# A change to a kernel

A Trainium2 kernel in raw Bass. Each change is traced through the code before it is run; then its result is given, and at the end why.

## The inputs

From the reference program:

~~~python
kernel_name = 'mk_gnn_ffn_d4_gnn_r16_832aa2'
~~~

The reference program's inputs, by name, type and shape:

~~~text
x: float32 [3125, 256]
src: int32 [50000]
dst: int32 [50000]
edge_type_16: int32 [50000]
edge_weight1: float32 [50000, 1]
L0_gnn_W1_l: float32 [256, 256]
L0_gnn_b1: float32 [256]
L0_gnn_W1_r: float32 [256, 256]
L0_gnn_W2_l: float32 [256, 256]
L0_gnn_b2: float32 [256]
L0_gnn_W2_r: float32 [256, 256]
L0_ffn_gamma: float32 [256]
L0_ffn_beta: float32 [256]
L0_ffn_Wr: float32 [256, 8]
L0_ffn_br: float32 [8]
L0_ffn_W1: float32 [8, 256, 512]
L0_ffn_b1: float32 [8, 512]
L0_ffn_W2: float32 [8, 512, 256]
L0_ffn_b2: float32 [8, 256]
L1_gnn_weight: float32 [8, 256, 256]
L1_gnn_w_comp: float32 [16, 8]
L1_gnn_h_bias: float32 [256]
L1_gnn_loop_weight: float32 [256, 256]
L1_ffn_gate_w: float32 [256, 8]
L1_ffn_gate_b: float32 [8]
L1_ffn_w1: float32 [8, 256, 1024]
L1_ffn_b1: float32 [8, 1024]
L1_ffn_w2: float32 [8, 1024, 256]
L1_ffn_b2: float32 [8, 256]
L2_gnn_W: float32 [256, 256]
L2_gnn_att: float32 [4, 128]
L2_ffn_Wg: float32 [256, 8]
L2_ffn_bg: float32 [8]
L2_ffn_W1: float32 [8, 256, 512]
L2_ffn_b1: float32 [8, 512]
L2_ffn_W2: float32 [8, 512, 256]
L2_ffn_b2: float32 [8, 256]
L3_gnn_W1: float32 [256, 256]
L3_gnn_al1: float32 [4, 64]
L3_gnn_ar1: float32 [4, 64]
L3_gnn_b1: float32 [256]
L3_gnn_W2: float32 [256, 256]
L3_gnn_al2: float32 [4, 64]
L3_gnn_ar2: float32 [4, 64]
L3_gnn_b2: float32 [256]
L3_ffn_sW1: float32 [256, 256]
L3_ffn_sb1: float32 [256]
L3_ffn_sW2: float32 [256, 128]
L3_ffn_sb2: float32 [128]
L3_ffn_sW3: float32 [128, 256]
L3_ffn_sb3: float32 [256]
L3_ffn_eW1: float32 [4, 256, 128]
L3_ffn_eb1: float32 [4, 128]
L3_ffn_eW2: float32 [4, 128, 64]
L3_ffn_eb2: float32 [4, 64]
L3_ffn_eW3: float32 [4, 64, 256]
L3_ffn_eb3: float32 [4, 256]
L3_ffn_gW: float32 [256, 4]
L3_ffn_gb: float32 [4]
~~~

## The kernel

This version passes the check below. Parts that the changes do not touch are left out, as marked.

~~~python
from contextlib import ExitStack
import concourse.bass as bass
from concourse import mybir
F32 = mybir.dt.float32
BF16 = mybir.dt.bfloat16
I32 = mybir.dt.int32
ALU = mybir.AluOpType
ACT = mybir.ActivationFunctionType
AX = mybir.AxisListType.X
P = 128
N = 3125
NT = -(-N // P)
NP = NT * P
TAIL = N - (NT - 1) * P
D = 256
KD = D // P
E = 50000
EP, EC = 125, 400
GS = 256
GC = GS // P
NG = (E - NT) // GS + NT
R = 16
NB = 8
HEADS = 4
HC = D // HEADS
TW = D + HEADS
U = 5
NI = NT // U
RING = 4
EPS = 1e-5
FAR = -1.0e30
FLT_MAX = 3.4028234663852886e38
assert EP * EC == E and NT % U == 0 and NG % RING == 0
class Stage:
    def __init__(self, nc, name):
        self.nc, self.name, self.sems, self.ctx = nc, name, [], ExitStack()
    def sb(self, name, shape, dt=F32):
        return self.ctx.enter_context(self.nc.sbuf_tensor(f"{self.name}_{name}", shape, dt))
    def ps(self, name, shape, dt=F32):
        return self.ctx.enter_context(self.nc.psum_tensor(f"{self.name}_{name}", shape, dt))
    def sem(self, name):
        self.sems.append(self.nc.alloc_semaphore(f"{self.name}_{name}"))
        return self.sems[-1]
    def block(self):
        return self.blocks.enter_context(self.nc.Block())
    def __enter__(self):
        self.blocks = ExitStack()
        return self
    def __exit__(self, *failed):
        self.blocks.close()
        self.nc.clear_and_free_semaphores(self.sems)
        self.nc.all_engine_barrier()
        self.ctx.close()
class Own:
    def __init__(self, eng, sem):
        self.eng, self.sem, self.total, self.base, self.n = eng, sem, 0, 0, 0
    def loop(self, i, per):
        self.total += self.n
        self.n, self.base, self.per = 0, self.total + i * per, per
    def end(self, count):
        assert self.n == self.per, (self.n, self.per)
        self.total += count * self.per
        self.base, self.n = self.total, 0
    def step(self, ins):
        ins.then_inc(self.sem, 1)
        self.n += 1
        self.eng.wait_ge(self.sem, self.base + self.n)
# ... lines 68 to 72 left out
    m.slots = nc.dram_tensor("slots", (NG * GS, 4), I32).ap()
# ... lines 74 to 87 left out
        hot = st.sb("hot", [EP, EC, NT])
# ... lines 89 to 106 left out
        block = st.block()
# ... lines 108 to 196 left out
        block = st.block()
# ... lines 198 to 214 left out
def norm(nc, m, name, source, table=None, scale_shift=None):
# ... lines 216 to 223 left out
        block = st.block()
# ... lines 225 to 266 left out
def over_tiles(nc, m, name, sources, weights, width, bias, epilogue, prologue=None, per=(1, 1), XT=None,
               transposed=(), store=None, scalar_step=None, extra=None):
    S = len(sources)
    K = S * KD
    with Stage(nc, name) as st:
        rows = st.sb("rows", [P, U, S * D])
# ... lines 273 to 275 left out
        turned = st.ps("turned", [P, 2, 512])
        total = st.ps("total", [P, 2, 512])
        own, loaded, rows_in, turned_in, cols_in, total_in, taken = (
            st.sem(n) for n in ("own", "loaded", "rows_in", "turned_in", "cols_in", "total_in", "taken"))
# ... lines 280 to 283 left out
        st.post, st.posted, st.stored = post, posted, stored
        block = st.block()
# ... lines 286 to 350 left out
        def _(pe):
# ... lines 352 to 357 left out
            def product(t, s):
# ... lines 359 to 379 left out
def flat(buf, t):
    return buf[:, bass.ds(t, 1), :].rearrange("p a d -> p (a d)")
# ... lines 382 to 385 left out
def over_edges(nc, m, name, table, column, weighted=False):
    width = D if weighted else TW
    with Stage(nc, name) as st:
        slot = st.sb("slot", [P, RING, GC, 4], I32)
        got = st.sb("got", [P, RING, GC, TW])
        hot = st.sb("hot", [P, RING, GC, P])
        agg = st.ps("agg", [P, RING, 512])
        slot_in = [st.sem(f"slot_in{s}") for s in range(RING)]
        rows_in = [st.sem(f"rows_in{s}") for s in range(RING)]
        own, hot_in, summed, added, turn, cleared = (st.sem(n) for n in ("own", "hot_in", "summed", "added", "turn", "cleared"))
        block = st.block()
        @block.sync
        def _(sp):
            slots = m.slots.rearrange("(c p) w -> p c w", p=P)
# ... lines 400 to 404 left out
        def _(gp):
            gp.wait_ge(cleared, 1)
            with gp.Fori(0, NG // RING) as i:
                for s in range(RING):
                    gp.wait_ge(slot_in[s], i * 16 + 16)
                    gp.sem_inc(turn)
                    for k in range(GC):
                        gp.indirect_dma_start(out=got[:, s, k, 0:D], out_offset=None, in_=table,
                                              in_offset=bass.IndirectOffsetOnAxis(ap=slot[:, s, k, column:column + 1], axis=0)
                                              ).then_inc(rows_in[s], 16)
        @block.vector
        def _(v):
# ... lines 417 to 421 left out
            with v.Fori(0, NG // RING) as i:
                window = []
# ... lines 424 to 475 left out
def gates(nc, m, name, experts, kind):
    with Stage(nc, name) as st:
        shape = [P, NT, experts]
        iota = st.sb("iota", [P, experts])
# ... lines 480 to 482 left out
        own, counted, asked, raised = (st.sem(n) for n in ("own", "counted", "asked", "raised"))
        block = st.block()
# ... lines 485 to 490 left out
        def _(v):
            me = Own(v, own)
            def spread(ap):
                return ap.unsqueeze(2).broadcast_to(shape)
            def exp():
                v.sem_inc(asked)
                asks[0] += 1
                v.wait_ge(raised, asks[0])
# ... lines 499 to 537 left out
def add_biases(nc, m, name, biases, gated=None):
    count = sum(b.shape[0] for b in biases)
    with Stage(nc, name) as st:
        b = st.sb("b", [count, D])
        gate = st.sb("gate", [P, U, count])
        turned = st.ps("turned", [P, U, P])
        total = st.ps("total", [P, U, 512])
        cold = st.sb("cold", [count, U, P])
        own, loaded, gate_in, turned_in, cold_in, total_in = (
            st.sem(n) for n in ("own", "loaded", "gate_in", "turned_in", "cold_in", "total_in"))
        block = st.block()
        @block.sync
        def _(sp):
            at = 0
# ... lines 552 to 580 left out
def bias_columns(nc, m, name, vectors, out):
    count = sum(x.shape[0] * x.shape[1] // P for x in vectors)
    with Stage(nc, name) as st:
        rows = st.sb("rows", [count, P])
        turned = st.ps("turned", [P, count])
        loaded, turned_in, copied = st.sem("loaded"), st.sem("turned_in"), st.sem("copied")
        block = st.block()
        @block.sync
        def _(sp):
            at = 0
# ... lines 591 to 603 left out
def experts_over_all(nc, m, name, w1, w2):
    count, _, H = w1.shape
    MB = H // P
    WIDE = U * P
    HALF = WIDE // 2
# ... lines 609 to 611 left out
    with Stage(nc, name) as st:
# ... lines 613 to 621 left out
        block = st.block()
# ... lines 623 to 631 left out
        def _(pe):
            def first(i, n):
# ... lines 634 to 636 left out
                for q in range(MB * 2):
                    mb, half = divmod(q, 2)
                    c = (i * UNITS + n) * MB * 2 + q
                    at = sp * WIDE + half * HALF
# ... lines 641 to 662 left out
        def _(a):
            a.sem_inc(act_in, HB)
            a.sem_inc(out_in, 2 * U)
            with a.Fori(0, count // RINGE) as i:
                for n in range(UNITS):
# ... lines 668 to 672 left out
                    for q in range(MB * 2):
                        mb, half = divmod(q, 2)
                        a.wait_ge(hid_in, (i * UNITS + n) * MB * 2 + q + 1)
                        nc.scalar.activation(act[:, n % 2, mb, half * HALF:(half + 1) * HALF], hid[:, q % HB, 0:HALF], ACT.Gelu,
                                             bias=b1s[:, n // NI, mb:mb + 1]).then_inc(act_in, 1)
# ... lines 678 to 693 left out
def relations(nc, m, name, bases, comp, table):
    PAIRS = R // 2
    BANKS = 4
    with Stage(nc, name) as st:
# ... lines 698 to 700 left out
        rows = st.sb("rows", [P, U, D])
        cols = st.sb("cols", [P, U, KD, P])
        outs = st.sb("outs", [P, U, R, D])
        turned = st.ps("turned", [P, 2, 512])
        total = st.ps("total", [P, BANKS, 512])
        own, loaded, mixed, rows_in, turned_in, cols_in, total_in, by_act, by_dve = (
            st.sem(n) for n in ("own", "loaded", "mixed", "rows_in", "turned_in", "cols_in", "total_in", "by_act", "by_dve"))
        outs_free, stored = st.sem("outs_free"), [st.sem(f"stored{s}") for s in range(U)]
        block = st.block()
# ... lines 710 to 750 left out
        def _(a):
            with a.Fori(0, NI) as i:
# ... lines 753 to 756 left out
                for s in range(U):
# ... lines 758 to 761 left out
                    for j in range(0, PAIRS, 2):
                        a.wait_ge(total_in, t * PAIRS + j + 1)
                        nc.scalar.copy(outs[:, s, 2 * j:2 * j + 2, :].rearrange("p r d -> p (r d)"), total[:, j % BANKS, :]).then_inc(by_act, 1)
        @block.tensor
        def _(pe):
            pe.wait_ge(mixed, 1)
            def turn(t, s):
                pe.wait_ge(rows_in, t + 1)
# ... lines 770 to 773 left out
                ins.then_inc(turned_in, 1)
            def product(t, s):
# ... lines 776 to 796 left out
        me.step(v.scalar_tensor_tensor(out=flat(m.X, t), in0=tmp[:, s, :], scalar=0.0, in1=flat(m.X, t), op0=ALU.max, op1=ALU.add))
    return epilogue
def take_places(nc, m, name, capacity, room):
    EX = 8
    with Stage(nc, name) as st:
        shape = [P, NT, EX]
        hot, ahead, excl = (st.sb(n, shape) for n in ("hot", "ahead", "excl"))
        zeros = st.sb("zeros", [P, NT])
        iota_e, node = st.sb("iota_e", [P, EX]), st.sb("node", [P, NT])
        pos, expert, kept, lost, rowf, spare = (st.sb(n, [P, NT]) for n in ("pos", "expert", "kept", "lost", "rowf", "spare"))
        sums = st.ps("sums", [P, 2, 512])
        own, counted, asked, summed = (st.sem(n) for n in ("own", "counted", "asked", "summed"))
        block = st.block()
# ... lines 810 to 816 left out
        def _(pe):
            pe.wait_ge(asked, 1)
            nc.tensor.matmul(sums[:, 0, 0:NT * EX], m.earlier[:, :], hot[:, :, :].rearrange("p t e -> p (t e)"), start=True, stop=True)
            nc.tensor.matmul(sums[:, 1, 0:NT * EX], m.ones[:, :], hot[:, :, :].rearrange("p t e -> p (t e)"), start=True, stop=True).then_inc(summed, 1)
# ... lines 821 to 853 left out
def clear_rows(nc, name, table, count):
    with Stage(nc, name) as st:
        per = count // P
        zeros = st.sb("zeros", [P, per * D])
        made, out = st.sem("made"), st.sem("out")
        block = st.block()
# ... lines 860 to 863 left out
        def _(sp):
            sp.wait_ge(made, 1)
            sp.dma_start(table[0:count, :].rearrange("(p t) d -> p (t d)", p=P), zeros[:, :]).then_inc(out, 16)
            sp.wait_ge(out, 16)
def experts_with_room(nc, m, name, taken_rows, made_rows, w1, w2, b2, room):
    count, _, H = w1.shape
    MB = H // P
    RT = room // P
    B = 2
    HB, YB = 3, 2
    with Stage(nc, name) as st:
        rows = st.sb("rows", [P, B, RT, D])
# ... lines 876 to 882 left out
        turned = st.ps("turned", [P, KD, 512])
        hid = st.ps("hid", [P, HB, 512])
        out = st.ps("out", [P, YB, 512])
        w_in = [st.sem(f"w_in{u}") for u in range(B)]
        stored = [st.sem(f"stored{u}") for u in range(B)]
        own, outs_free, done, turned_in, cols_in, hid_in, act_in, out_in, out_taken = (
            st.sem(n) for n in ("own", "outs_free", "done", "turned_in", "cols_in", "hid_in", "act_in", "out_in", "out_taken"))
        block = st.block()
        @block.sync
        def _(sp):
            def load(e, u):
                sp.wait_ge(done, e + 1)
                sp.dma_start(rows[:, u, :, :], taken_rows[bass.ds(e * room, room), :].rearrange("(t p) d -> p t d", p=P)).then_inc(w_in[u], 16)
                sp.dma_start(w1s[:, u, :, :], w1[bass.ds(e, 1)].rearrange("a (k p) h -> p (a k) h", p=P)).then_inc(w_in[u], 16)
                sp.dma_start(w2s[:, u, :, :], w2[bass.ds(e, 1)].rearrange("a (k p) d -> p (a k) d", p=P)).then_inc(w_in[u], 16)
                sp.dma_start(b2s[:, u, :], b2[bass.ds(e, 1), :]).then_inc(w_in[u], 16)
# ... lines 899 to 902 left out
        def _(gp):
            with gp.Fori(0, count // B) as i:
                for u in range(B):
                    e = i * B + u
                    gp.wait_ge(out_taken, YB + e * RT + RT)
                    gp.dma_start(made_rows[bass.ds(e * room, room), :].rearrange("(t p) d -> p t d", p=P), outs[:, u, :, :]).then_inc(stored[u], 16)
# ... lines 909 to 911 left out
        def _(pe):
            with pe.Fori(0, count // B) as i:
                for u in range(B):
# ... lines 915 to 919 left out
                    ins.then_inc(turned_in, 1)
# ... lines 921 to 935 left out
        def _(a):
            a.sem_inc(act_in, HB - 1)
            with a.Fori(0, count // B) as i:
                for u in range(B):
                    e = i * B + u
                    nc.scalar.copy(b1s[:, u, :], m.B1[:, bass.ds(e * MB, MB)]).then_inc(own, 1)
                    a.wait_ge(own, e + 1)
                    a.wait_ge(turned_in, e + 1)
                    nc.scalar.copy(cols[:, u, :, :].rearrange("p k n -> p (k n)"), turned[:, :, 0:room].rearrange("p k n -> p (k n)")).then_inc(cols_in, 1)
                    for mb in range(MB):
                        a.wait_ge(hid_in, e * MB + mb + 1)
                        nc.scalar.activation(act[:, u, mb, :], hid[:, mb % HB, 0:room], ACT.Relu, bias=b1s[:, u, mb:mb + 1]).then_inc(act_in, 1)
        @block.vector
        def _(v):
            v.sem_inc(out_taken, YB)
            v.sem_inc(done, B)
            v.sem_inc(outs_free, B)
            with v.Fori(0, count // B) as i:
                for u in range(B):
                    v.wait_ge(outs_free, i * B + u + 1)
                    for j in range(RT):
                        v.wait_ge(out_in, (i * B + u) * RT + j + 1)
                        v.tensor_copy(outs[:, u, j, :], out[:, j % YB, 0:D]).then_inc(out_taken, 1)
                    v.sem_inc(done)
def gather_back(nc, m, name, rows):
    LIMIT = 10000.0
    with Stage(nc, name) as st:
        idx = st.sb("idx", [P, U], I32)
        got = st.sb("got", [P, U, D])
        val, mask, low = st.sb("val", [P, U, D]), st.sb("mask", [P, U, D]), st.sb("low", [P, U, D])
        own, staged, got_in, turn = (st.sem(n) for n in ("own", "staged", "got_in", "turn"))
        block = st.block()
        @block.gpsimd
        def _(gp):
            with gp.Fori(0, NI) as i:
                gp.wait_ge(staged, i + 1)
                gp.sem_inc(turn)
                for s in range(U):
                    gp.indirect_dma_start(out=got[:, s, :], out_offset=None, in_=rows,
                                          in_offset=bass.IndirectOffsetOnAxis(ap=idx[:, s:s + 1], axis=0)).then_inc(got_in, 16)
        @block.vector
        def _(v):
            me = Own(v, own)
            with v.Fori(0, NI) as i:
                v.tensor_copy(idx[:, :], m.GET[:, bass.ds(i * U, U)]).then_inc(staged, 1)
# ... lines 981 to 988 left out
                me.step(v.tensor_tensor(mask[:, :, :], got[:, :, :], mask[:, :, :], ALU.subtract))
                me.step(v.tensor_tensor(got[:, :, :], mask[:, :, :], mask[:, :, :], ALU.mult))
                me.step(v.tensor_scalar(got[:, :, :], got[:, :, :], -1.0, 1.0, ALU.mult, ALU.add))
                me.step(v.tensor_tensor(low[:, :, :], low[:, :, :], got[:, :, :], ALU.mult))
                me.step(v.scalar_tensor_tensor(out=low[:, :, :], in0=mask[:, :, :], scalar=LIMIT, in1=low[:, :, :], op0=ALU.mult, op1=ALU.add))
                x = m.X[:, bass.ds(i * U, U), :]
                me.step(v.tensor_tensor(x, x, low[:, :, :], ALU.add))
            me.end(NI)
class Spread:
    def __init__(self, st, vectors):
        self.vectors = vectors
        self.tile = st.sb("spread", [P, len(vectors), D])
        self.loaded = st.sem("spread_in")
    def load(self, dma):
        for k, vector in enumerate(self.vectors):
            out = self.tile[:, k, :]
            if len(vector.shape) == 2:
                out = out.rearrange("p (h c) -> p h c", h=HEADS)
            dma.dma_start(out, vector.partition_broadcast(P)).then_inc(self.loaded, 16)
    def wait(self, eng):
        eng.wait_ge(self.loaded, 16 * len(self.vectors))
def heads(buf, t):
    return buf[:, bass.ds(t, 1), :].rearrange("p a (h c) -> p (a h) c", h=HEADS)
def attention_terms(nc, m, name, weight, transposed, to_source, to_destination):
    kept = {}
    def extra(st):
        kept["spread"] = Spread(st, [to_source, to_destination])
        kept["product"] = st.sb("product", [P, HEADS, HC])
        return kept["spread"]
    def prologue(v, me):
        kept["spread"].wait(v)
        me.step(v.memset(m.STATE[:, :, :], FAR))
    def epilogue(v, me, t, s, total):
        here = bass.ds(t, 1)
        rows = heads(m.AGG, t)
        product = kept["product"][:, :, :]
        spread = kept["spread"].tile
        me.step(v.tensor_copy(rows[:, :, 0:HC], total.rearrange("p (h c) -> p h c", h=HEADS)))
# ... lines 1027 to 1204 stand in the diff
        weight, inverse = st.sb("weight", [P, NT, HEADS]), st.sb("inverse", [P, NT, HEADS])
        empty = st.sb("empty", [P, NT, HEADS])
        value = st.sb("value", [P, NT, D])
        low = st.sb("low", [P, 2, U, D])
        own, low_in, exp_in = st.sem("own"), st.sem("low_in"), st.sem("exp_in")
        block = st.block()
        @block.sync
        def _(sp):
            if spread:
                spread.load(sp)
        @block.vector
        def _(v):
            me = Own(v, own)
            sums_of_weights = m.AGG[:, :, :].rearrange("p t (h c) -> p t h c", h=HEADS)[:, :, :, HC]
            if bias is None:
                me.step(v.tensor_scalar(weight[:, :, :], sums_of_weights, 1e-16, None, ALU.add))
            else:
                me.step(v.tensor_scalar(empty[:, :, :], sums_of_weights, 0.0, None, ALU.is_le))
                me.step(v.tensor_tensor(weight[:, :, :], sums_of_weights, empty[:, :, :], ALU.add))
                spread.wait(v)
            me.step(v.reciprocal(inverse[:, :, :], weight[:, :, :]))
            def before(g):
                part = slice(g * U, (g + 1) * U)
                here = value[:, part, :]
                for t in range(g * U, (g + 1) * U):
                    ins = v.tensor_tensor(value[:, t, :].rearrange("p (h c) -> p h c", h=HEADS),
                                          m.AGG[:, t, :].rearrange("p (h c) -> p h c", h=HEADS)[:, :, 0:HC],
                                          inverse[:, t, :].unsqueeze(2).broadcast_to([P, HEADS, HC]), ALU.mult)
                me.step(ins)
                if residual is not None:
                    me.step(v.tensor_tensor(here, here, residual[:, part, :], ALU.add))
                if bias is not None:
                    me.step(v.tensor_tensor(here, here, spread.tile[:, 0:1, :].broadcast_to([P, U, D]), ALU.add))
                v.tensor_scalar(low[:, g % 2, :, :], here, 0.0, None, ALU.min).then_inc(low_in, 1)
            def after(g):
                part = slice(g * U, (g + 1) * U)
                here = value[:, part, :]
                v.wait_ge(exp_in, g + 1)
                me.step(v.scalar_tensor_tensor(out=here, in0=here, scalar=0.0, in1=low[:, g % 2, :, :], op0=ALU.max, op1=ALU.add))
                if add_to:
                    me.step(v.scalar_tensor_tensor(out=out[:, part, :], in0=here, scalar=-1.0, in1=out[:, part, :], op0=ALU.add, op1=ALU.add))
                else:
                    me.step(v.tensor_scalar(out[:, part, :], here, -1.0, None, ALU.add))
            for g in range(NI):
                before(g)
                if g:
                    after(g - 1)
            after(NI - 1)
        @block.scalar
        def _(a):
            for g in range(NI):
                a.wait_ge(low_in, g + 1)
                nc.scalar.activation(low[:, g % 2, :, :], low[:, g % 2, :, :], ACT.Exp).then_inc(exp_in, 1)
def store_rows(nc, name, rows, table):
    with Stage(nc, name) as st:
        out = st.sem("out")
        block = st.block()
        @block.sync
        def _(sp):
            sp.dma_start(table.rearrange("(t p) d -> p t d", p=P), rows[:, :, :]).then_inc(out, 16)
            sp.wait_ge(out, 16)
# ... lines 1266 to 1272 stand in the diff
        attention_out(nc, m, name + "_out", out, add_to, bias=bias, residual=residual)
def small_networks(nc, m, name, nets):
    WIDE = U * P
    HALF = WIDE // 2
    HB, YB = 4, 3
    with Stage(nc, name) as st:
        loaded = st.sem("loaded")
        tiles = []
        for j, (w1, w2, w3, _, _) in enumerate(nets):
            h1, h2 = w1.shape[1], w2.shape[1]
            tiles.append((st.sb(f"w1_{j}", [P, KD, h1]), st.sb(f"w2_{j}", [P, h1 // P, h2]), st.sb(f"w3_{j}", [h2, D]), h1 // P, h2))
        act1 = st.sb("act1", [P, 2, 2, WIDE])
        act2 = st.sb("act2", [P, 2, WIDE])
        hid = st.ps("hid", [P, HB, 512])
        out = st.ps("out", [P, YB, 512])
        hid_in, act_in, out_in, out_taken = (st.sem(n) for n in ("hid_in", "act_in", "out_in", "out_taken"))
        J = len(nets)
        units = [(j, layer, mb, half) for j in range(J) for layer in (1, 2)
                 for mb in range(tiles[j][3] if layer == 1 else 1) for half in range(2)]
        UN = len(units)
        ends = {(j, layer): max(n for n, u in enumerate(units) if u[:2] == (j, layer)) + 1 for j in range(J) for layer in (1, 2)}
        block = st.block()
# ... lines 1295 to 1301 left out
        def _(pe):
            pe.wait_ge(loaded, 48 * J)
            def hidden(i, n):
# ... lines 1305 to 1308 left out
                if layer == 1:
                    for k in range(KD):
                        ins = nc.tensor.matmul(bank, t1[:, k, mb * P:(mb + 1) * P], m.XT[:, k, bass.ds(i * WIDE + half * HALF, HALF)],
# ... lines 1312 to 1333 left out
        def _(a):
            a.sem_inc(act_in, HB - 2)
            a.sem_inc(out_in, 2 * U)
            with a.Fori(0, NI) as i:
                for n, (j, layer, mb, half) in enumerate(units):
                    h2 = tiles[j][4]
                    a.wait_ge(hid_in, i * UN + n + 1)
                    if layer == 1:
                        nc.scalar.activation(act1[:, j % 2, mb, half * HALF:(half + 1) * HALF], hid[:, n % HB, 0:HALF], ACT.Relu,
                                             bias=m.B1[:, nets[j][3] + mb:nets[j][3] + mb + 1]).then_inc(act_in, 1)
                    else:
                        a.wait_ge(out_in, 2 * U + (i * J + j - 1) * U if not (j == 0) else (i * J + 1) * U)
                        nc.scalar.activation(act2[0:h2, j % 2, half * HALF:(half + 1) * HALF], hid[0:h2, n % HB, 0:HALF], ACT.Relu,
                                             bias=m.B1[0:h2, nets[j][4]:nets[j][4] + 1]).then_inc(act_in, 1)
        @block.vector
        def _(v):
            v.sem_inc(out_taken, YB)
            with v.Fori(0, NI) as i:
                for j in range(J):
                    for s in range(U):
# ... lines 1354 to 1357 left out
                        v.scalar_tensor_tensor(out=x, in0=out[:, (j * U + s) % YB, 0:D], scalar=m.GATE[:, bass.ds(t, 1), j:j + 1].rearrange("p a d -> p (a d)"),
                                               in1=x, op0=ALU.mult, op1=ALU.add).then_inc(out_taken, 1)
def whole_gate(nc, m, name, column):
    with Stage(nc, name) as st:
        block = st.block()
# ... lines 1363 to 1365 left out
def narrow_columns(nc, m, name, vectors, out, at):
    count, width = vectors.shape
    with Stage(nc, name) as st:
        rows = st.sb("rows", [count, width])
        turned = st.ps("turned", [width, count])
        loaded, turned_in = st.sem("loaded"), st.sem("turned_in")
        block = st.block()
        @block.sync
        def _(sp):
            sp.dma_start(rows[:, :], vectors).then_inc(loaded, 16)
        @block.tensor
        def _(pe):
            pe.wait_ge(loaded, 16)
            nc.tensor.transpose(turned[:, :], rows[:, :], m.ident[0:count, 0:count]).then_inc(turned_in, 1)
        @block.vector
        def _(v):
            v.wait_ge(turned_in, 1)
            v.tensor_copy(out[0:width, at:at + count], turned[:, :])
class Memory:
    def __init__(self, nc, ctx):
        def sb(name, shape, dt=F32):
            return ctx.enter_context(nc.sbuf_tensor(name, shape, dt))
        self.X = sb("X", [P, NT, D])
        self.XN = sb("XN", [P, NT, D])
        self.window = sb("window", [1, NG], I32)
        self.ident = sb("ident", [P, P])
        self.earlier = sb("earlier", [P, P])
        self.ones = sb("ones", [P, P])
        self.iota = sb("iota", [P, P])
# ... lines 1395 to 1397 left out
    def buffer(self, ctx, name, shape, dt=F32):
        self.uses += 1
        return ctx.enter_context(self.nc.sbuf_tensor(f"{name}_{self.uses}", shape, dt))
# ... lines 1401 to 1417 left out
def capacity_layer(nc, m, name, a):
# ... lines 1419 to 1421 left out
    taken = nc.dram_tensor("taken_rows", (EX * room + NP, D), F32).ap()
# ... lines 1423 to 1463 left out
def program(nc, a, out):
    with ExitStack() as ctx:
        m = Memory(nc, ctx)
        rows = nc.dram_tensor("rows_table", (NP, D), F32).ap()
# ... lines 1468 to 1497 left out
        for k, (out_, add_to, residual) in enumerate(((m.XN, False, None), (m.X, True, m.XN))):
            n = str(k + 1)
            attention_layer(nc, m, "gat" + n, wide, a["L3_gnn_W" + n], False, a["L3_gnn_al" + n], a["L3_gnn_ar" + n],
                            out_, add_to, bias=a["L3_gnn_b" + n], residual=residual)
        small_layer(nc, m, "ffn3", a)
        with Stage(nc, "end") as st:
            stored = st.sem("stored")
# ... lines 1505 to 1524 left out
~~~

## The check

Each version is built for the chip and then run in the instruction-level simulator with its race detector on. The run must end, and the outputs must be finite and agree with the reference within bounds. A version can fail by a data race, a semaphore race, a deadlock, NaN or inf, wrong values, a read of memory that it has not written, or a refusal by the build. The simulator fills memory that was never written with NaN and refuses most reads of bytes that still belong to an earlier tile.

## Change 1, to the kernel above

~~~diff
--- before.py
+++ after.py
@@ -1027,178 +1027,229 @@
         me.step(v.tensor_tensor(product, rows[:, :, 0:HC], spread[:, 0, :].rearrange("p (h c) -> p h c", h=HEADS), ALU.mult))
         me.step(v.tensor_reduce(rows[:, :, HC], product, AX, ALU.add))
         me.step(v.tensor_tensor(product, rows[:, :, 0:HC], spread[:, 1, :].rearrange("p (h c) -> p h c", h=HEADS), ALU.mult))
-        me.step(v.tensor_reduce(m.STATE[:, here, HEADS:2 * HEADS].rearrange("p a d -> p (a d)"), product, AX, ALU.add))
+        me.step(v.tensor_reduce(m.STATE[:, here, 0:HEADS].rearrange("p a d -> p (a d)"), product, AX, ALU.add))
     over_tiles(nc, m, name, [from_xn(m)], [weight], D, None, epilogue, prologue=prologue, per=(1, 5),
                transposed=(0,) if transposed else (), extra=extra)
 def attention_over_edges(nc, m, name, table):
-    STATE = 3 * HEADS
     HW = HC + 1
-    with Stage(nc, name) as st:
-        slot = st.sb("slot", [P, RING, GC, 4], I32)
-        got = st.sb("got", [P, RING, GC, TW])
-        hot = st.sb("hot", [P, RING, GC, P])
-        cold = st.sb("cold", [P, RING, GC, P])
-        away = st.sb("away", [P, RING, GC * P])
-        spare = st.sb("spare", [P, HEADS, GC * P])
-        now = st.sb("now", [P, RING, STATE])
-        shift = st.sb("shift", [P, RING, HEADS])
-        raised = st.sb("raised", [P, RING, HEADS])
-        drop = st.sb("drop", [P, RING, HEADS])
-        factor = st.sb("factor", [P, RING, HEADS])
-        score = st.sb("score", [P, RING, GC, HEADS])
-        score2 = st.sb("score2", [P, RING, GC, HEADS])
+    B, Q = 5, 4
+    G, C = B * Q, B * GC
+    with Stage(nc, name) as st:
+        slot = st.sb("slot", [P, Q, C, 4], I32)
+        got = st.sb("got", [P, Q, C, TW])
+        hot = st.sb("hot", [P, Q, C, P])
+        cold = st.sb("cold", [P, 2, C, P])
+        away = st.sb("away", [P, 2, B, GC * P])
+        spare = st.sb("spare", [P, 2, HEADS, GC * P])
+        most = st.sb("most", [P, 2, B, HEADS])
+        now = st.sb("now", [P, 2, B, 2 * HEADS])
+        before = st.sb("before", [P, 2, B, HEADS])
+        drop = st.sb("drop", [P, 2, B, HEADS])
+        factor = st.sb("factor", [P, 2, B, HEADS])
+        score = st.sb("score", [P, 2, C, HEADS])
+        score2 = st.sb("score2", [P, 2, C, HEADS])
         far = st.sb("far", [P, 1])
         turned = st.ps("turned", [P, 512])
         lines = st.ps("lines", [P, 2, HEADS, GC * P])
         found_bank = st.ps("found", [P, 512])
-        found = found_bank[:, 0:RING * GC * 2 * HEADS].rearrange("p (s k j) -> p s k j", s=RING, k=GC)
+        found = found_bank[:, 0:C * 2 * HEADS].rearrange("p (k j) -> p k j", k=C)
         agg = st.ps("agg", [P, 2, 512])
-        slot_in = [st.sem(f"slot_in{s}") for s in range(RING)]
-        rows_in = [st.sem(f"rows_in{s}") for s in range(RING)]
+        slot_in = [st.sem(f"slot_in{q}") for q in range(Q)]
+        rows_in = [st.sem(f"rows_in{q}") for q in range(Q)]
         own, hot_in, summed, added, turn, cleared, turned_in, away_in = (
             st.sem(n) for n in ("own", "hot_in", "summed", "added", "turn", "cleared", "turned_in", "away_in"))
-        lines_in, raised_in, factor_in, found_in, scored, exps, scaled = (
-            st.sem(n) for n in ("lines_in", "raised_in", "factor_in", "found_in", "scored", "exps", "scaled"))
-        block = st.block()
+        lines_in, maxed, raised_in, factor_in, found_in, scored, exps, scaled = (
+            st.sem(n) for n in ("lines_in", "maxed", "raised_in", "factor_in", "found_in", "scored", "exps", "scaled"))
+        block = st.block()
+        def terms(q):
+            return got[:, q, :, :].rearrange("p k (h c) -> p k h c", h=HEADS)[:, :, :, HC]
         @block.sync
         def _(sp):
             slots = m.slots.rearrange("(c p) w -> p c w", p=P)
-            with sp.Fori(0, NG // RING) as i:
-                for s in range(RING):
-                    sp.wait_ge(added, i * RING + s + 1)
-                    sp.dma_start(slot[:, s, :, :], slots[:, bass.ds((i * RING + s) * GC, GC), :]).then_inc(slot_in[s], 16)
+            with sp.Fori(0, NG // G) as i:
+                for q in range(Q):
+                    sp.wait_ge(added, i * G + (q + 1) * B)
+                    sp.dma_start(slot[:, q, :, :], slots[:, bass.ds((i * Q + q) * C, C), :]).then_inc(slot_in[q], 16)
         @block.gpsimd
         def _(gp):
-            with gp.Fori(0, NG // RING) as i:
-                for s in range(RING):
-                    gp.wait_ge(slot_in[s], i * 16 + 16)
+            with gp.Fori(0, NG // G) as i:
+                for q in range(Q):
+                    gp.wait_ge(slot_in[q], i * 16 + 16)
                     gp.sem_inc(turn)
-                    for k in range(GC):
-                        gp.indirect_dma_start(out=got[:, s, k, :], out_offset=None, in_=table,
-                                              in_offset=bass.IndirectOffsetOnAxis(ap=slot[:, s, k, 0:1], axis=0)
-                                              ).then_inc(rows_in[s], 16)
+                    for k in range(C):
+                        gp.indirect_dma_start(out=got[:, q, k, :], out_offset=None, in_=table,
+                                              in_offset=bass.IndirectOffsetOnAxis(ap=slot[:, q, k, 0:1], axis=0)
+                                              ).then_inc(rows_in[q], 16)
         @block.vector
         def _(v):
             me = Own(v, own)
             me.step(v.memset(m.AGG[:, :, :], 0.0))
             me.step(v.memset(far[:, :], FAR))
             v.sem_inc(cleared)
-            v.sem_inc(added, RING)
-            with v.Fori(0, NG // RING) as i:
-                me.loop(i, RING * 11)
-                window = []
-                for s in range(RING):
-                    v.wait_ge(slot_in[s], i * 16 + 16)
-                    for k in range(GC):
-                        ins = v.tensor_scalar(hot[:, s, k, :], m.iota[:, :], slot[:, s, k, 2:3].bitcast(F32), None, ALU.is_equal)
-                    ins.then_inc(hot_in, 1)
-                    window.append(v.value_load(m.window[0:1, bass.ds(i * RING + s, 1)], min_val=0, max_val=NT - 1))
-                def raise_shift(s):
-                    g = i * RING + s
-                    cur = now[:, s, :]
-                    state = flat(m.STATE, window[s])
-                    me.step(v.tensor_copy(cur, state))
+            v.sem_inc(added, G)
+            v.sem_inc(maxed, 2)
+            with v.Fori(0, NG // G) as i:
+                me.loop(i, Q * (8 + 2 * B))
+                windows = {}
+                def make_hot(q):
+                    v.wait_ge(slot_in[q], i * 16 + 16)
+                    places = slot[:, q, :, 2:3].bitcast(F32)
+                    v.tensor_tensor(hot[:, q, :, :], m.iota[:, :].unsqueeze(1).broadcast_to([P, C, P]),
+                                    places.broadcast_to([P, C, P]), ALU.is_equal).then_inc(hot_in, 1)
+                    windows[q] = [v.value_load(m.window[0:1, bass.ds(i * G + q * B + s, 1)], min_val=0, max_val=NT - 1) for s in range(B)]
+                def largest(q, s):
+                    g = i * G + q * B + s
+                    w = (q * B + s) % 2
                     v.wait_ge(lines_in, g + 1)
                     v.wait_ge(away_in, g + 1)
+                    v.wait_ge(maxed, g + 1)
                     v.sem_inc(turn)
                     for h in range(HEADS):
-                        ins = v.tensor_tensor_reduce(out=spare[:, h, :], in0=away[:, s, :], in1=lines[:, s % 2, h, :], scale=1.0,
-                                                     scalar=cur[:, h:h + 1], op0=ALU.add, op1=ALU.max, accum_out=raised[:, s, h:h + 1])
+                        ins = v.tensor_tensor_reduce(out=spare[:, w, h, :], in0=away[:, q % 2, s, :], in1=lines[:, w, h, :], scale=1.0,
+                                                     scalar=FAR, op0=ALU.add, op1=ALU.max, accum_out=most[:, q % 2, s, h:h + 1])
+                    ins.then_inc(maxed, 1)
+                def raise_shifts(q):
+                    v.wait_ge(maxed, i * G + (q + 1) * B + 2)
+                    u = q % 2
+                    for s in range(B):
+                        ins = v.tensor_tensor(most[:, u, s, :], most[:, u, s, :], flat(m.STATE, windows[q][s])[:, 0:HEADS], ALU.add)
                     me.step(ins)
-                    me.step(v.tensor_tensor(shift[:, s, :], raised[:, s, :], cur[:, HEADS:2 * HEADS], ALU.add))
-                    me.step(v.scalar_tensor_tensor(out=shift[:, s, :], in0=shift[:, s, :], scalar=0.2, in1=shift[:, s, :], op0=ALU.mult, op1=ALU.max))
-                    v.tensor_copy(cur[:, 0:HEADS], raised[:, s, :])
-                    me.step(v.tensor_tensor(drop[:, s, :], cur[:, 2 * HEADS:STATE], shift[:, s, :], ALU.subtract))
-                    me.step(v.tensor_copy(cur[:, 2 * HEADS:STATE], shift[:, s, :]))
+                    me.step(v.scalar_tensor_tensor(out=most[:, u, :, :], in0=most[:, u, :, :], scalar=0.2, in1=most[:, u, :, :], op0=ALU.mult, op1=ALU.max))
+                    states = [flat(m.STATE, w) for w in windows[q]]
+                    def keep(s):
+                        return v.tensor_scalar(before[:, u, s, :], states[s][:, HEADS:2 * HEADS], 1.0, None, ALU.mult)
+                    me.step(keep(0))
+                    for s in range(B):
+                        shifts = states[s][:, HEADS:2 * HEADS]
+                        me.step(v.tensor_tensor(shifts, shifts, most[:, u, s, :], ALU.max))
+                        ins = v.tensor_scalar(now[:, u, s, :], states[s], 1.0, None, ALU.mult)
+                        if s + 1 < B:
+                            ins = keep(s + 1)
+                        me.step(ins)
                     v.sem_inc(raised_in)
-                    me.step(v.tensor_copy(state, cur))
-                def scores(s):
-                    g = i * RING + s
-                    v.wait_ge(found_in, g + 1)
-                    z = found[:, s, :, :]
-                    terms = got[:, s, :, :].rearrange("p k (h c) -> p k h c", h=HEADS)[:, :, :, HC]
-                    me.step(v.tensor_tensor(score[:, s, :, :], terms, z[:, :, 0:HEADS], ALU.add))
-                    me.step(v.scalar_tensor_tensor(out=score2[:, s, :, :], in0=score[:, s, :, :], scalar=0.2,
-                                                   in1=score[:, s, :, :], op0=ALU.mult, op1=ALU.max))
-                    me.step(v.tensor_tensor(score[:, s, :, :], score2[:, s, :, :], z[:, :, HEADS:2 * HEADS], ALU.subtract))
-                    me.step(v.tensor_scalar(score2[:, s, :, :], score[:, s, :, :], 0.0, None, ALU.min))
+                    me.step(v.tensor_tensor(drop[:, u, :, :], before[:, u, :, :], now[:, u, :, HEADS:2 * HEADS], ALU.subtract))
+                    v.sem_inc(raised_in)
+                def scores(q):
+                    v.wait_ge(found_in, i * Q + q + 1)
+                    u = q % 2
+                    me.step(v.tensor_tensor(score[:, u, :, :], terms(q), found[:, :, 0:HEADS], ALU.add))
+                    me.step(v.scalar_tensor_tensor(out=score2[:, u, :, :], in0=score[:, u, :, :], scalar=0.2,
+                                                   in1=score[:, u, :, :], op0=ALU.mult, op1=ALU.max))
+                    me.step(v.tensor_tensor(score[:, u, :, :], score2[:, u, :, :], found[:, :, HEADS:2 * HEADS], ALU.subtract))
+                    me.step(v.tensor_scalar(score2[:, u, :, :], score[:, u, :, :], 0.0, None, ALU.min))
                     v.sem_inc(scored)
-                def scale(s):
-                    v.wait_ge(exps, i * RING + s + 1)
-                    rows = got[:, s, :, :].rearrange("p k (h c) -> p (k h) c", h=HEADS)
-                    v.tensor_tensor(rows[:, :, 0:HC], rows[:, :, 0:HC], rows[:, :, HC:HW].broadcast_to([P, GC * HEADS, HC]), ALU.mult).then_inc(scaled, 1)
-                def add(s):
-                    g = i * RING + s
+                def scale(q):
+                    v.wait_ge(exps, i * Q + q + 1)
+                    for s in range(B):
+                        rows = got[:, q, s * GC:(s + 1) * GC, :].rearrange("p k (h c) -> p (k h) c", h=HEADS)
+                        v.tensor_tensor(rows[:, :, 0:HC], rows[:, :, 0:HC], rows[:, :, HC:HW].broadcast_to([P, GC * HEADS, HC]), ALU.mult).then_inc(scaled, 1)
+                def add(q, s):
+                    g = i * G + q * B + s
+                    if s == 0:
+                        v.wait_ge(factor_in, i * Q + q + 1)
                     v.wait_ge(summed, g + 1)
-                    v.wait_ge(factor_in, g + 1)
-                    rows = heads(m.AGG, window[s])
+                    v.wait_ge(added, g + G)
+                    rows = heads(m.AGG, windows[q][s])
                     for h in range(HEADS):
-                        ins = v.scalar_tensor_tensor(out=rows[:, h, :], in0=rows[:, h, :], scalar=factor[:, s, h:h + 1],
-                                                     in1=agg[:, s % 2, h * HW:(h + 1) * HW], op0=ALU.mult, op1=ALU.add)
+                        ins = v.scalar_tensor_tensor(out=rows[:, h, :], in0=rows[:, h, :], scalar=factor[:, q % 2, s, h:h + 1],
+                                                     in1=agg[:, (q * B + s) % 2, h * HW:(h + 1) * HW], op0=ALU.mult, op1=ALU.add)
                     ins.then_inc(added, 1)
-                    v.wait_ge(added, RING + g + 1)
-                for step, s in ((raise_shift, 0), (raise_shift, 1), (scores, 0), (raise_shift, 2), (scale, 0), (scores, 1), (add, 0),
-                                (raise_shift, 3), (scale, 1), (scores, 2), (add, 1), (scale, 2), (scores, 3), (add, 2), (scale, 3), (add, 3)):
-                    step(s)
-            me.end(NG // RING)
+                make_hot(0)
+                for q in range(Q):
+                    largest(q, 0)
+                    largest(q, 1)
+                    if q:
+                        add(q - 1, 0)
+                    if q + 1 < Q:
+                        make_hot(q + 1)
+                    for s in range(2, B):
+                        largest(q, s)
+                        if q and s + 1 < B:
+                            add(q - 1, s - 1)
+                    raise_shifts(q)
+                    if q:
+                        add(q - 1, B - 2)
+                    scores(q)
+                    if q:
+                        add(q - 1, B - 1)
+                    scale(q)
+                for s in range(B):
+                    add(Q - 1, s)
+            me.end(NG // G)
         @block.scalar
         def _(a):
             a.wait_ge(cleared, 1)
-            with a.Fori(0, NG // RING) as i:
-                def factors(s):
-                    a.wait_ge(raised_in, i * RING + s + 1)
-                    nc.scalar.activation(factor[:, s, :], drop[:, s, :], ACT.Exp).then_inc(factor_in, 1)
-                def exp(s):
-                    a.wait_ge(scored, i * RING + s + 1)
-                    terms = got[:, s, :, :].rearrange("p k (h c) -> p k h c", h=HEADS)[:, :, :, HC]
-                    nc.scalar.activation(terms, score2[:, s, :, :], ACT.Exp).then_inc(exps, 1)
-                for s in range(RING):
-                    a.wait_ge(turned_in, i * RING + s + 1)
-                    nc.scalar.copy(cold[:, s, :, :].rearrange("p k n -> p (k n)"), turned[:, 0:GC * P])
-                    nc.scalar.activation(away[:, s, :], turned[:, 0:GC * P], ACT.Identity, bias=far[:, 0:1], scale=-FAR).then_inc(away_in, 1)
-                for step, s in ((factors, 0), (factors, 1), (exp, 0), (factors, 2), (exp, 1), (factors, 3), (exp, 2), (exp, 3)):
-                    step(s)
+            with a.Fori(0, NG // G) as i:
+                def turn_in(q):
+                    for s in range(B):
+                        a.wait_ge(turned_in, i * G + q * B + s + 1)
+                        nc.scalar.copy(cold[:, q % 2, s * GC:(s + 1) * GC, :].rearrange("p k n -> p (k n)"), turned[:, 0:GC * P])
+                        nc.scalar.activation(away[:, q % 2, s, :], turned[:, 0:GC * P], ACT.Identity, bias=far[:, 0:1], scale=-FAR).then_inc(away_in, 1)
+                turn_in(0)
+                for q in range(Q):
+                    if q + 1 < Q:
+                        turn_in(q + 1)
+                    a.wait_ge(raised_in, 2 * (i * Q + q) + 2)
+                    nc.scalar.activation(factor[:, q % 2, :, :], drop[:, q % 2, :, :], ACT.Exp).then_inc(factor_in, 1)
+                    a.wait_ge(scored, i * Q + q + 1)
+                    nc.scalar.activation(terms(q), score2[:, q % 2, :, :], ACT.Exp).then_inc(exps, 1)
         @block.tensor
         def _(pe):
-            with pe.Fori(0, NG // RING) as i:
-                def turn_hot(s):
-                    g = i * RING + s
-                    pe.wait_ge(hot_in, g + 1)
-                    if s:
+            with pe.Fori(0, NG // G) as i:
+                def turn_hot(q, s):
+                    g = i * G + q * B + s
+                    if s == 0:
+                        pe.wait_ge(hot_in, i * Q + q + 1)
+                    if q or s:
                         pe.wait_ge(away_in, g)
                     for k in range(GC):
-                        ins = nc.tensor.transpose(turned[:, k * P:(k + 1) * P], hot[:, s, k, :], m.ident[:, :])
+                        ins = nc.tensor.transpose(turned[:, k * P:(k + 1) * P], hot[:, q, s * GC + k, :], m.ident[:, :])
                     ins.then_inc(turned_in, 1)
-                def spread(s):
-                    g = i * RING + s
-                    pe.wait_ge(rows_in[s], i * 16 * GC + 16 * GC)
-                    if s >= 2:
-                        pe.wait_ge(raised_in, g - 1)
+                def spread(q, s):
+                    g = i * G + q * B + s
+                    if s == 0:
+                        pe.wait_ge(rows_in[q], i * 16 * C + 16 * C)
+                    pe.wait_ge(maxed, g + 1)
                     for h in range(HEADS):
                         for k in range(GC):
                             at = h * HW + HC
-                            ins = nc.tensor.transpose(lines[:, s % 2, h, k * P:(k + 1) * P],
-                                                      got[:, s, k, at:at + 1].broadcast_to([P, P]), m.ident[:, :])
+                            ins = nc.tensor.transpose(lines[:, (q * B + s) % 2, h, k * P:(k + 1) * P],
+                                                      got[:, q, s * GC + k, at:at + 1].broadcast_to([P, P]), m.ident[:, :])
                     ins.then_inc(lines_in, 1)
-                def find(s):
-                    g = i * RING + s
-                    pe.wait_ge(raised_in, g + 1)
-                    pe.wait_ge(away_in, g + 1)
-                    if s:
-                        pe.wait_ge(scored, g)
+                def find(q):
+                    pe.wait_ge(raised_in, 2 * (i * Q + q) + 1)
+                    pe.wait_ge(away_in, i * G + (q + 1) * B)
+                    for k in range(C):
+                        ins = nc.tensor.matmul(found[:, k, :], cold[:, q % 2, k, :], now[:, q % 2, k // GC, :], start=True, stop=True)
+                    ins.then_inc(found_in, 1)
+                def total(q, s):
+                    g = i * G + q * B + s
+                    pe.wait_ge(scaled, g + 1)
+                    pe.wait_ge(added, g + G - 1)
                     for k in range(GC):
-                        ins = nc.tensor.matmul(found[:, s, k, :], cold[:, s, k, :], now[:, s, HEADS:STATE], start=True, stop=True)
-                    ins.then_inc(found_in, 1)
-                def total(s):
-                    g = i * RING + s
-                    pe.wait_ge(scaled, g + 1)
-                    pe.wait_ge(added, RING - 1 + g if s >= 2 else RING + i * RING)
-                    for k in range(GC):
-                        ins = nc.tensor.matmul(agg[:, s % 2, 0:TW], hot[:, s, k, :], got[:, s, k, :], start=(k == 0), stop=(k == GC - 1))
+                        ins = nc.tensor.matmul(agg[:, (q * B + s) % 2, 0:TW], hot[:, q, s * GC + k, :], got[:, q, s * GC + k, :],
+                                               start=(k == 0), stop=(k == GC - 1))
                     ins.then_inc(summed, 1)
-                for step, s in ((turn_hot, 0), (turn_hot, 1), (turn_hot, 2), (turn_hot, 3), (spread, 0), (spread, 1), (find, 0),
-                                (spread, 2), (find, 1), (total, 0), (spread, 3), (find, 2), (total, 1), (find, 3), (total, 2), (total, 3)):
-                    step(s)
+                for s in range(B):
+                    turn_hot(0, s)
+                for q in range(Q):
+                    spread(q, 0)
+                    spread(q, 1)
+                    if q:
+                        total(q - 1, 0)
+                        total(q - 1, 1)
+                    for s in range(2, B):
+                        if q + 1 < Q:
+                            turn_hot(q + 1, s - 2)
+                        spread(q, s)
+                        if q:
+                            total(q - 1, s)
+                    if q + 1 < Q:
+                        turn_hot(q + 1, B - 2)
+                        turn_hot(q + 1, B - 1)
+                    find(q)
+                for s in range(B):
+                    total(Q - 1, s)
 def attention_out(nc, m, name, out, add_to, bias=None, residual=None):
     with Stage(nc, name) as st:
         spread = Spread(st, [bias]) if bias is not None else None
@@ -1266,7 +1317,7 @@
 def attention_layer(nc, m, name, wide, weight, transposed, to_source, to_destination, out, add_to, bias=None, residual=None):
     with ExitStack() as held:
         m.AGG = m.buffer(held, "AGG", [P, NT, TW])
-        m.STATE = m.buffer(held, "STATE", [P, NT, 3 * HEADS])
+        m.STATE = m.buffer(held, "STATE", [P, NT, 2 * HEADS])
         attention_terms(nc, m, name + "_terms", weight, transposed, to_source, to_destination)
         store_rows(nc, name + "_table", m.AGG, wide)
         attention_over_edges(nc, m, name + "_edges", wide)
~~~

### Trace

1. The hunks.
- `attention_terms`: the destination term moves to `STATE[0:HEADS]`.
- `attention_over_edges`, buffers: batches of B=5 groups, Q=4 slots, G=20, C=10. New are `most` and `before` and the semaphore `maxed`. `slot`, `got`, `hot`, `cold`, `away` and `spare` grow, and `found` becomes one [P,10,8] view.
- Sync and GpSimd: one slot DMA and 10 gathers per batch.
- Vector: `make_hot`, `largest`, `raise_shifts`, `scores`, `scale`, `add`, in a new order.
- Scalar: `turn_in`, and one `factor` and one exp per batch.
- Tensor: `turn_hot`, `spread`, `find`, `total`, reordered.
- `attention_layer`: `STATE` shrinks to 8 columns.

2. Counts. NG = 49975//256 + 25 = 220, so there are 11 trips, and 11·4·10 = 440 = 220·GC chunks. `me.step` per batch: `raise_shifts` has 3 + 2·5 + 1 = 14 and `scores` has 4, which makes 18 = 8 + 2B. The assert holds.

3. SBUF, bytes per partition.
- Stage: `slot` 640, `got` 41600, `hot` 20480, `cold` 10240, `away` 10240, `spare` 8192, small tiles about 1450. Sum about 92.8 KB.
- Resident: `X` and `XN` 51200, `AGG` 26000, `STATE` 800, `window` 880, four constants 2048. Sum about 80.9 KB.
- The total is about 174 KB against about 213 KB. Lines 1395 to 1397 are left out; the printed margin is 39 KB.
- PSUM: `turned` 1, `lines` 4, `found` 1, `agg` 2, which gives 8 banks. `found` uses 80 columns.

4. Operands. `places.broadcast_to([P, C, P])` is an fp32 SBUF view starting at partition 0. `largest`, `scores` and `add` each take one PSUM input. `find` is [128,128] by [128,8]. `STATE[4:8]` holds FAR from the prologue memset, and `STATE[0:4]` is written by the epilogue.

5. Does `maxed` act as two-deep credit? It starts at 2. `spread` g waits for g+1, which means `largest` g−2 is complete, and that is the last reader of `lines[w]`. `largest` g waits the same value before it rewrites `spare[w]`. `raise_shifts` waits for i·20+(q+1)·5+2, which covers all five groups: 7 for i=0, q=0 and 222 at the end. Only Vector increments it.

6. Does `added` guard `agg`, `AGG` and the ring? It starts at 20.
- `add` g waits for g+20, so add g−1 is complete. Two groups on one window are therefore serialized.
- `total` g waits for g+19, so add g−2 has left bank g%2.
- Sync at i=0 needs 5, 10, 15, 20 and passes. At i=1, q=0 it needs 25, so adds 0 to 4 are complete. At i=10, q=3 it needs 220, so adds up to 199 are complete.
- Those adds follow `summed`, so the PE reads of `got[q]` and `hot[q]` are complete before `slot_in[q]` frees the gathers and `make_hot`.
- `rows_in[q]` waits for 160(i+1), the full count, and the next gathers on q depend on those adds.

7. Is there a cycle? Running q=0 and q=1:
- PE `turn_hot(0,0..4)` alternates with Scalar `turn_in(0)`.
- Vector runs L(0,0), L(0,1), `make_hot(1)`, and PE `turn_hot(1,0)` then has `hot_in` 2. Scalar is in `turn_in(1)` and supplies `away_in`.
- `spread(0,2)` needs only L(0,0). `find(0)` needs `raised_in` 1.
- At q=1 PE runs spread(1,0), spread(1,1), total(0,0), total(0,1), turn_hot(2,0), spread(1,2), total(0,2). Vector runs L0, L1, add(0,0), make_hot(2), L2, add(0,1), L3, add(0,2), L4, raise, add(0,3), scores, add(0,4).
- total(0,2) needs add(0,0), and total(0,3) needs add(0,1), which comes before L3. total(0,4) needs add(0,2), and it precedes `find(1)`.
- Scalar enters `turn_in(2)` only after exp(0), which needs scores(0), an earlier step. `factor_in` for add(0,0) precedes that exp.
- Every wait is met by an earlier step, so no deadlock forms. The tail alternates total and add.

8. Is `cold[q%2]` rewritten too early? `turn_in(q+2)` follows `a.wait_ge(scored, ...)` of batch q, and scores(q) waited on `found_in`, so `find(q)` is complete. For `turn_in(0)` of the next trip the last `scored` covers find(2) and find(3). `away[q%2]` was read by largest(q), which completed before `raised_in`, and Scalar waited on that.

9. `turned`. `turn_hot` waits on `away_in` g except at q=0, s=0. There PE has passed `scaled` for batch 3. That follows `exps`, scores(3) and `find(3)`'s wait for `away_in` i·20+20. The increment sits on the second reader, and the Trainium skill, "PSUM — Partial Sum Buffer", gives the Scalar queue as strict FIFO; the `cold` copy is the earlier instruction.

10. The removed wait `pe.wait_ge(scored, g)` in `find`. Is `found` still being read when find(q+1) writes it? find(q+1) waits for `raised_in` 2(q+1)+1. Vector increments that after its `me.step` waits, later than all four waited steps of scores(q). The bank is free.

11. Same-engine hazards in `raise_shifts`.
- The five adds write disjoint `most[u,s]` and read `STATE[0:4]`. The step waits on the last.
- `keep(0)` is stepped, the max into `shifts` is stepped, then the `now` copy and `keep(s+1)` are both readers of `STATE`, with one wait on the second.
- The next max therefore follows both reads. The `now` write carries no increment of its own except at s=4, and it is covered through the later instruction on the in-order Vector queue.
- `now[u]` is rewritten at batch q+2, after scores(q) saw `found_in`. `drop[u]` and `score2[u]` are rewritten after `exps` of batch q.
- `factor[u]` at q+2 needs `raised_in` from raise(q+2). Its readers add(q,·) are earlier. add(q,4) is followed by scale(q+1), and add(q+1,0) waits for `added` to cover it before raise(q+2).
- `most[u]` is written by `largest` after raise(q−2)'s waited steps.

12. `raised_in` has two Vector increments per batch, in program order, with PE waiting for the odd value and Scalar for the even one. `hot_in` has two increments close together (make_hot(0), make_hot(1)), both from Vector instructions, which complete in order.

13. Values.
- `most` = leaky(group maximum + destination term), and the shift becomes max(old shift, `most`). Leaky is monotone, so this equals the earlier running form.
- A node without edges in the group gives FAR+dst = −1e30, and leaky gives −2e29.
- On a first visit `drop` = −1e30+2e29 = −8e29 and exp gives 0 on a zero `AGG`. On a later visit `drop` is 0 and the factor is 1. All values are finite and `drop` ≤ 0.
- `now[s]` and `before[s]` are taken per group in sequence, and the adds apply in the same sequence, so a repeated window rescales correctly.
- Padding rows find zeros, and their score is clamped by the min.

14. Registers. `windows` keeps up to about 10 to 15 loaded values live in a trip of 20 loads, against 4 before. The Trainium skill does not say how many registers the engine has, so the printed lines show no refusal.

15. Forecast. No certain fault was found. The riskiest access is find(q+1) writing `found` without the `scored` wait, closed by `pe.wait_ge(raised_in, 2 * (i * Q + q) + 1)`. The remaining risks are register pressure at build and the un-incremented `now` write. A pass is expected.

Verdict before the run: it passes the check (chance of passing: 66 in 100).

### Result

The version passed the check.

## Why change 1 passed

A near version failed with a data race:

~~~text
RaceCondition: Single-core race (core 0)
WRITE(STATE_18) without proper synchronization with prior op READ(STATE_18) which is DVE instruction #3949, but this WRITE is only synchronized with DVE instructions through #3948.
Prior Instruction I-9181 : DVE TensorScalarPtr wait:S[gat0_edges_own]>=R[DVE_tmp_9178] out=[dt.float32@gat0_edges_now_set:[[80, 128], [1, 8]]] in=[dt.float32@STATE_18_set:R[DVE_tmp_9131][[200, 128], [1, 8]], 1] op0=AluOpType.mult reverse0=False op1=AluOpType.bypass reverse1=False apply_transpose=False is_tensor_scalar_addr=False is_scalar_tensor_tensor=False is_tensor_tensor_scan=False negate_second_output=False 
[cut]
~~~

From that version to this one:

~~~diff
--- before.py
+++ after.py
@@ -1090,5 +1090,5 @@
             v.sem_inc(maxed, 2)
             with v.Fori(0, NG // G) as i:
-                me.loop(i, Q * (B + 8))
+                me.loop(i, Q * (8 + 2 * B))
                 windows = {}
                 def make_hot(q):
@@ -1116,10 +1116,15 @@
                     me.step(ins)
                     me.step(v.scalar_tensor_tensor(out=most[:, u, :, :], in0=most[:, u, :, :], scalar=0.2, in1=most[:, u, :, :], op0=ALU.mult, op1=ALU.max))
+                    states = [flat(m.STATE, w) for w in windows[q]]
+                    def keep(s):
+                        return v.tensor_scalar(before[:, u, s, :], states[s][:, HEADS:2 * HEADS], 1.0, None, ALU.mult)
+                    me.step(keep(0))
                     for s in range(B):
-                        state = flat(m.STATE, windows[q][s])
-                        v.tensor_scalar(before[:, u, s, :], state[:, HEADS:2 * HEADS], 1.0, None, ALU.mult)
-                        me.step(v.tensor_tensor(state[:, HEADS:2 * HEADS], state[:, HEADS:2 * HEADS], most[:, u, s, :], ALU.max))
-                        ins = v.tensor_scalar(now[:, u, s, :], state, 1.0, None, ALU.mult)
-                    me.step(ins)
+                        shifts = states[s][:, HEADS:2 * HEADS]
+                        me.step(v.tensor_tensor(shifts, shifts, most[:, u, s, :], ALU.max))
+                        ins = v.tensor_scalar(now[:, u, s, :], states[s], 1.0, None, ALU.mult)
+                        if s + 1 < B:
+                            ins = keep(s + 1)
+                        me.step(ins)
                     v.sem_inc(raised_in)
                     me.step(v.tensor_tensor(drop[:, u, :, :], before[:, u, :, :], now[:, u, :, HEADS:2 * HEADS], ALU.subtract))
~~~

The weakest place is the shift update in `raise_shifts`, where Vector reads and rewrites `m.STATE` at windows held in registers (`R[DVE_tmp_9131]` in the message), so two groups of a batch may name one tile.

In the near version the copy into `now[:, u, s, :]` carried no increment inside the loop. The message names that copy as the prior read: DVE #3949, output `gat0_edges_now_set`, 8 columns. The write is cut off. It is likely the next group's max into `state[:, HEADS:2 * HEADS]`, synchronized only through #3948, likely the previous stepped max.

The rule comes from the message: a compute instruction's write needs a semaphore wait or an explicit drain covering an earlier compute instruction's read of the same bytes, also when both are on Vector. The Trainium skill, "VectorE: DVE Perf Modes", states this need for read-after-write; of write-after-read it does not say, so harm on the chip is not run.

This version steps `keep(0)`, then the max, then issues the `now` copy and `keep(s + 1)` with `me.step(ins)` on the later one. The message counts synchronization "through" an instruction number, so that wait covers both reads before the next max. It also puts a wait between the `before` copy and the max, which the near version lacked; the message does not report that pair. The count becomes 3 + 2·5 + 1 + 4 = 18 = `8 + 2 * B`.

The trace in hindsight. Step 11 decided it: "The next max therefore follows both reads". Step 15 ranked `found` as the riskiest access, whereas the near version failed on `STATE`.

Step 8 holds in "largest(q), which completed before `raised_in`, and Scalar waited on that", also for `turn_in(0)` of the next trip: Scalar has by then waited on `raised_in` of batches 2 and 3. Step 14, "about 10 to 15 loaded values", holds: 14 still to be used at the end of `make_hot(q + 1)`, since `add(q - 1, 0)` comes before it (4 + 5 + 5).

The result settles both open doubts for the build and the simulator: registers suffice, and the un-incremented `now` write is covered. Step 3 rested on left-out lines, step 14 on an unknown register count. Step 3 also miscounts the small tiles: they sum to 1604 bytes, not about 1450, so the stage takes about 93.0 KB; the total of about 174 KB holds.

To carry over. When one Vector loop reads and rewrites a buffer at register-held offsets that may coincide, check that each write follows a semaphore wait on the last earlier reader or on a later compute instruction of that engine, or an explicit drain, and recount the `me.loop` steps.
